# DLRM forward pass: embedding lookups, pairwise interactions and a three-layer MLP

A Trainium2 kernel in raw Bass, and a series of changes to it. Each change is traced through the code, then its result is given.

The batch is cut into macro-tiles of 256 samples, which the tensor, scalar and vector engines walk in the same software-pipelined order: macro-tile m is gathered and multiplied while the tail (pairs and MLP layers) of m - 1 is finished. Twenty features arrive as gathered or loaded rows that the tensor engine transposes into the two `x_ps` banks; the other seven come from matmuls of one-hot matrices `hot`, which the vector engine builds from `ids_all`, with tables kept in SBUF as high and low float32r parts. In the last macro-tile, `EXTRA` of the seven selected features are gathered instead. The scalar engine empties `x_ps` into `x` and `picked`, and the Gram products, pair transposes and three layers follow through `gram_ps` and the tail banks. Everything between engines is ordered by counting semaphores; for the `x_ps` and tail banks, `x_before`, `x_bank_of` and `tail_at` compute the bank and the count from a fixed order of uses.

## The inputs

The reference program's inputs, by name, type and shape:

~~~text
r_dense_features: float32 [2048, 128]
ids: int32 [2048, 26]
tbl_0: float32 [12500, 128]
tbl_1: float32 [1000, 128]
tbl_2: float32 [12500, 128]
tbl_3: float32 [1000, 128]
tbl_4: float32 [125000, 128]
tbl_5: float32 [1000, 128]
tbl_6: float32 [1000, 128]
tbl_7: float32 [1000, 128]
tbl_8: float32 [1000, 128]
tbl_9: float32 [1000, 128]
tbl_10: float32 [12500, 128]
tbl_11: float32 [1000, 128]
tbl_12: float32 [12500, 128]
tbl_13: float32 [1000, 128]
tbl_14: float32 [12500, 128]
tbl_15: float32 [1250, 128]
tbl_16: float32 [1250, 128]
tbl_17: float32 [12500, 128]
tbl_18: float32 [1250, 128]
tbl_19: float32 [1000, 128]
tbl_20: float32 [12500, 128]
tbl_21: float32 [1000, 128]
tbl_22: float32 [12500, 128]
tbl_23: float32 [1250, 128]
tbl_24: float32 [12500, 128]
tbl_25: float32 [1000, 128]
W_top1: float32 [607, 512]
b_top1: float32 [512]
W_top2: float32 [512, 256]
b_top2: float32 [256]
W_top3: float32 [256, 1]
~~~

## The kernel

This version passes the check below.

~~~python
from contextlib import ExitStack
import concourse.bass as bass
from concourse import mybir
F32 = mybir.dt.float32
F32R = mybir.dt.float32r
I32 = mybir.dt.int32
ALU = mybir.AluOpType
ACT = mybir.ActivationFunctionType
P = 128
QUAD = 32
PER = P // QUAD
TILES = 2
BANK = 512
NUM_TABLES = 26
SELECTED = [3, 5, 7, 9, 11, 13, 6]
EXTRA = 4
def runs(features):
    out, i = [], 0
    while i < len(features):
        step = features[i + 1] - features[i] if i + 1 < len(features) else 1
        step = step if step > 0 else 1
        n = 1
        while i + n < len(features) and features[i + n] - features[i + n - 1] == step:
            n += 1
        out.append((i, features[i], step, n))
        i += n
    return out
def dlrm_kernel(nc: bass.Bass, dense, ids, selected_ids, tables, W1, b1, W2, b2, W3, out):
    B, D = dense.shape
    NT = len(tables)
    F = NT + 1
    H1, H2 = W1.shape[1], W2.shape[1]
    PAIRS = F * (F - 1) // 2
    MACRO = TILES * P
    NM = B // MACRO
    KC = next(k for k in range(1, 9) if PAIRS % k == 0 and PAIRS // k <= P)
    KP = PAIRS // KC
    N1, N2 = H1 // P, H2 // P
    GROUPS = MACRO // PER
    first_pair = [f * F - f * (f + 1) // 2 for f in range(F)]
    assert D == P and F <= QUAD and MACRO <= BANK and (N1, N2) == (4, 2)
    NS = len(SELECTED)
    SROWS = tables[SELECTED[0]].shape[0]
    VC = 8
    VK = SROWS // VC
    assert all(tables[f].shape[0] == SROWS for f in SELECTED) and VK * VC == SROWS and VK <= P
    HALF = VC // 2
    ID_PARTS = [range(0, 2), range(2, NS)]
    HOTS = 2
    RAWS = P * QUAD // (VC * D)
    PARTS = ("hi", "lo")
    selected_features = [f + 1 for f in SELECTED]
    gathered_features = [f for f in range(F) if f not in selected_features]
    assert gathered_features[0] == 0
    quads = [gathered_features[i:i + 4] for i in range(0, len(gathered_features), 4)]
    feature_groups = [quads, quads[:-1] + [quads[-1][:2], quads[-1][2:]] if NS % 2 else quads]
    extra_features = selected_features[NS - EXTRA:]
    extra_groups = [extra_features[i:i + 4] for i in range(0, EXTRA, 4)]
    UNIT_BANKS = 2
    PER_BANK = 4
    UNIT = UNIT_BANKS * PER_BANK
    UNITS = P // PER // UNIT
    SW = PER * F
    EARLY = 2
    def is_last(m):
        return isinstance(m, int) and m == NM - 1
    def num_selected(m):
        return NS - EXTRA if is_last(m) else NS
    def groups(m, t):
        return feature_groups[t] + (extra_groups if is_last(m) else [])
    def x_order(m):
        def group(t, g0, g1=None):
            return [("rows", t, g) for g in range(len(groups(m, t)))[g0:g1]]
        def table(*js):
            return [("table", j) for j in js if not is_last(m) and j < num_selected(m + 1)]
        return (group(0, EARLY, 4) + table(0) + group(0, 4) + table(1, 2) + group(1, 0, 4) + table(3)
                + group(1, 4, 5) + table(4) + group(1, 5) + table(5, 6, 7)
                + [("next rows", 0, g) for g in range(EARLY) if not is_last(m)])
    X_USES = len(x_order(0))
    assert X_USES % 2 == 0
    def x_before(m, k, i=None):
        first = NS + EARLY + k - (EXTRA if is_last(m) else 0)
        return m * X_USES + first if i is None else m * (X_USES // 2) + (first + 1 - i) // 2
    def x_use(m, *step):
        if step[:2] == ("rows", 0) and step[2] < EARLY:
            return step[2] - EARLY
        if isinstance(m, int) and m < 0:
            return X_USES - EARLY - NS + step[1]
        return x_order(m).index(step)
    def x_bank_of(m, k):
        return (NS + EARLY + k - (EXTRA if is_last(m) else 0)) % 2
    def x_end(m, t):
        return x_use(m, "rows", t, len(groups(m, t)) - 1) + 1
    assert F % 2 == 1 and 2 * GROUPS == P
    pair_banks = [list(range(f, min(f + 8, F - 1), 2)) for f in range(0, F - 1, 8)]
    Q_CHUNK = len(pair_banks)
    Q_H1 = Q_CHUNK + KC
    Q_H2 = Q_H1 + N1
    Q_Y = Q_H2 + N2
    T_USES = Q_Y + 1
    assert T_USES % 2 == 0
    def tail_at(m, q):
        if is_last(m):
            return q % 4, m * (T_USES // 2) + (q // 4 + 1) if q % 4 < 2 else q // 4
        return q % 2, m * (T_USES // 2) + (q // 2 + 1)
    with ExitStack() as ctx:
        def sb(name, shape, dt=F32):
            return ctx.enter_context(nc.sbuf_tensor(name, shape, dt))
        def ps(name, shape):
            return ctx.enter_context(nc.psum_tensor(name, shape, F32))
        def sem(name):
            return ctx.enter_context(nc.semaphore(name))
        ident = sb("ident", [P, P])
        ids_sb = sb("ids_sb", [P, B // P, NT], I32)
        idx = [sb(f"idx{t}", [P, NT], I32) for t in range(TILES)]
        rows = [sb(f"rows{t}", [P, len(gathered_features), D]) for t in range(TILES)]
        x = [sb(f"x{t}", [D, P, QUAD]) for t in range(TILES)]
        dense_new = sb("dense_new", [D, PER, GROUPS])
        dense_t = [sb(f"dense_t_{part}", [D, PER, GROUPS], F32R) for part in PARTS]
        gram = sb("gram", [P, F, GROUPS])
        pairs = sb("pairs", [GROUPS, PER, PAIRS])
        pairs_t = sb("pairs_t", [KP, 2, KC, MACRO], F32R)
        w1d = [sb(f"w1d_{part}", [P, H1], F32R) for part in PARTS]
        w1p = [sb(f"w1p_{part}", [KP, KC, H1], F32R) for part in PARTS]
        w2 = [sb(f"w2_{part}", [P, N1, H2], F32R) for part in PARTS]
        w3 = sb("w3", [P, N2])
        bias1 = sb("bias1", [P, N1])
        bias2 = sb("bias2", [P, N2])
        h1_new = sb("h1_new", [P, 2, MACRO])
        h1 = sb("h1", [P, 2, N1, MACRO], F32R)
        h2 = sb("h2", [P, N2, MACRO])
        y = sb("y", [GROUPS, NM, PER])
        table_hi = [sb(f"table_hi{j}", [VK, VC, D], F32R) for j in range(NS)]
        table_lo = [sb(f"table_lo{j}", [VK, VC, D], F32R) for j in range(NS)]
        picked = sb("picked", [D, NS, MACRO])
        x_flat = x[1][:].rearrange("d b f -> d (b f)")
        RAW = VC * D
        table_raw = [x_flat[0:VK, i * RAW:(i + 1) * RAW].rearrange("k (c d) -> k c d", c=VC) for i in range(RAWS)]
        w1p_raw = sb("w1p_raw", [KP, KC, H1])
        w2_raw = gram[:].rearrange("p f g -> p (f g)")[:, 0:N1 * H2].rearrange("p (c n) -> p c n", c=N1)
        w1a_raw = h1_new[:].rearrange("p a b -> p (a b)")
        w1b_raw = h2[:].rearrange("p c b -> p (c b)")
        assert N1 * H2 <= F * GROUPS and 2 * MACRO == H1 == N2 * MACRO
        picked_flat = picked[:].rearrange("d j b -> d (j b)")
        extra_at = [(NS - EXTRA) * MACRO + t * EXTRA * D for t in range(TILES)]
        extra_rows = [picked_flat[:, a:a + EXTRA * D].rearrange("p (j d) -> p j d", j=EXTRA) for a in extra_at]
        row_i = sb("row_i", [P, VC], I32)
        row_f = sb("row_f", [P, VC])
        ids_all = sb("ids_all", [P, NS, MACRO], I32)
        hot = [sb(f"hot{i}", [VK, VC, MACRO], F32R) for i in range(HOTS)]
        x_ps = [ps(f"x_ps{i}", [P, 4, P]) for i in range(2)]
        gram_ps = [ps(f"gram_ps{i}", [P, UNIT_BANKS, BANK]) for i in range(2)]
        tail_ps = [ps(f"tail_ps{i}", [P, BANK]) for i in range(2)]
        tail_banks = tail_ps + [b[:].rearrange("p a b -> p (a b)") for b in x_ps]
        ids_loaded = [sem("ids_loaded_first"), sem("ids_loaded_rest")]
        dense_loaded = [sem(f"dense_loaded{t}") for t in range(TILES)]
        weights_loaded = sem("weights_loaded")
        raw_loaded = [sem(f"raw_loaded{i}") for i in range(RAWS)]
        hi_ready = sem("hi_ready")
        lo_ready = sem("lo_ready")
        ids_all_loaded = [sem(f"ids_all_loaded{h}") for h in range(2)]
        iota_ready = sem("iota_ready")
        rows_ready = sem("rows_ready")
        ident_ready = sem("ident_ready")
        pads_ready = sem("pads_ready")
        w_summed = sem("w_summed")
        w_hi_ready = [sem("w_hi_ready_act"), sem("w_hi_ready_dve")]
        w_lo_ready = sem("w_lo_ready")
        idx_ready = sem("idx_ready")
        extra_gathered = [[sem(f"extra_gathered{t}_{g}") for g in range(len(extra_groups))] for t in range(TILES)]
        gathers_begun = sem("gathers_begun")
        gathered = [[sem(f"gathered{t}_{g}") for g in range(len(feature_groups[t]))] for t in range(TILES)]
        hot_ready = sem("hot_ready")
        x_filled = sem("x_filled")
        x_moved = [sem(f"x_moved{i}") for i in range(2)]
        joined = [sem(f"joined{t}") for t in range(TILES)]
        dense_hi_kept = sem("dense_hi_kept")
        dense_kept = sem("dense_kept")
        pairs_hi_moved = sem("pairs_hi_moved")
        h1_moved = sem("h1_moved")
        h1_split = sem("h1_split")
        gram_filled = sem("gram_filled")
        gram_moved = [sem("gram_moved_act"), sem("gram_moved_dve")]
        tail_begun = sem("tail_begun")
        tail_filled = sem("tail_filled")
        tail_moved = [sem(f"tail_moved{i}") for i in range(4)]
        stored = sem("stored")
        def wait_tail_moved(eng, m, q):
            i, n = tail_at(m, q)
            eng.wait_ge(tail_moved[i], n + 1)
        def wait(eng, s, value):
            if not isinstance(value, int) or value > 0:
                eng.wait_ge(s, value)
        block = ctx.enter_context(nc.Block())
        @block.sync
        def _(sp):
            def load_dense(m, t):
                sp.dma_start(rows[t][:, 0, :], dense[bass.ds((m * TILES + t) * P, P), :]).then_inc(dense_loaded[t], 16)
            def load_ids_all(m, h):
                js = slice(ID_PARTS[h][0], ID_PARTS[h][-1] + 1)
                src = selected_ids[js, bass.ds(m * MACRO, MACRO)]
                sp.dma_start(ids_all[:, js, :], src.partition_broadcast(P)).then_inc(ids_all_loaded[h], 16)
            def load_weights():
                sp.dma_start(w1a_raw, W1[0:D, :]).then_inc(weights_loaded, 16)
                sp.dma_start(w1b_raw, W1[D + PAIRS:, :]).then_inc(weights_loaded, 16)
                sp.dma_start(w1p_raw[:],
                             W1[D:D + PAIRS, :].rearrange("(c k) n -> k c n", k=KP)).then_inc(weights_loaded, 16)
                sp.dma_start(w2_raw, W2.rearrange("(c p) n -> p c n", p=P)).then_inc(weights_loaded, 16)
                sp.dma_start(w3[:], W3.rearrange("(c p) o -> p (c o)", p=P),
                             allow_slow_non_contiguous=True).then_inc(weights_loaded, 16)
                sp.dma_start(bias1[:], b1.rearrange("(c p) -> p c", p=P),
                             allow_slow_non_contiguous=True).then_inc(weights_loaded, 16)
                sp.dma_start(bias2[:], b2.rearrange("(c p) -> p c", p=P),
                             allow_slow_non_contiguous=True).then_inc(weights_loaded, 16)
            def load_ids(t0, t1, loaded):
                src = ids[t0 * P:t1 * P, :].rearrange("(t p) f -> p t f", p=P)
                sp.dma_start(ids_sb[:, t0:t1, :], src).then_inc(loaded, 16)
            load_ids(0, TILES, ids_loaded[0])
            load_ids_all(0, 0)
            for j in range(NS):
                if j >= RAWS:
                    sp.wait_ge(hi_ready, j - RAWS + 1)
                    sp.wait_ge(lo_ready, j - RAWS + 1)
                src = tables[SELECTED[j]].rearrange("(k c) d -> k c d", c=VC)
                sp.dma_start(table_raw[j % RAWS], src).then_inc(raw_loaded[j % RAWS], 16)
                if j == 1:
                    load_ids_all(0, 1)
                if j == RAWS - 1:
                    load_ids(TILES, B // P, ids_loaded[1])
                    for t in range(TILES):
                        load_dense(0, t)
                if j == NS - 2:
                    load_weights()
            def next_inputs(m):
                for h in range(2):
                    sp.wait_ge(hot_ready, (m - 1) * (2 * NS) + 2 * (ID_PARTS[h][-1] + 1))
                    load_ids_all(m, h)
                for t in range(TILES):
                    sp.wait_ge(x_filled, x_before(m - 1, x_end(m - 1, t)))
                    load_dense(m, t)
            with sp.Fori(1, NM - 1) as m:
                next_inputs(m)
            next_inputs(NM - 1)
            i, n = tail_at(NM - 1, Q_Y)
            sp.wait_ge(tail_moved[i], n + 1)
            sp.dma_start(out.rearrange("(m g s) o -> g m (s o)", m=NM, s=PER), y[:]).then_inc(stored, 16)
            sp.wait_ge(stored, 16)
        @block.gpsimd
        def _(pool):
            def gather(m, t):
                if isinstance(m, int) and m == 0:
                    pool.wait_ge(ids_loaded[0], 16)
                    ids_t = ids_sb[:, t, :]
                else:
                    pool.wait_ge(idx_ready, (m - 1) * TILES + (t + 1))
                    pool.sem_inc(gathers_begun, 1)
                    ids_t = idx[t]
                for g, features in enumerate(feature_groups[t]):
                    for f in features:
                        if f > 0:
                            gather_table(rows[t][:, gathered_features.index(f), :], f - 1, ids_t, gathered[t][g])
            def gather_table(dst, table, ids_t, done):
                pool.indirect_dma_start(
                    out=dst, out_offset=None, in_=tables[table],
                    in_offset=bass.IndirectOffsetOnAxis(ap=ids_t[:, table:table + 1], axis=0)).then_inc(done, 16)
            def gather_extra(t):
                for g, features in enumerate(extra_groups):
                    for f in features:
                        gather_table(extra_rows[t][:, extra_features.index(f), :], f - 1, idx[t], extra_gathered[t][g])
            pool.iota(row_i[:], pattern=[[1, VC]], base=0, channel_multiplier=VC).then_inc(iota_ready, 1)
            pool.memset(ident[:], 0.0).then_inc(ident_ready, 1)
            pool.wait_ge(ident_ready, 1)
            pool.affine_select(out=ident[:], in_=ident[:], compare_op=ALU.not_equal, fill=1.0, base=0,
                               pattern=[[-1, P]], channel_multiplier=1).then_inc(ident_ready, 1)
            for t in range(TILES):
                gather(0, t)
            with pool.Fori(1, NM - 1) as m:
                for t in range(TILES):
                    gather(m, t)
            gather(NM - 1, 0)
            pool.wait_ge(joined[1], NM - 1)
            pool.sem_inc(gathers_begun, 1)
            gather_extra(0)
            gather(NM - 1, 1)
            gather_extra(1)
        @block.tensor
        def _(pe):
            def x_bank(m, k):
                i = x_bank_of(m, k)
                wait(pe, x_moved[i], x_before(m, k, i))
                return x_ps[i]
            def transposes(m, t, g0, g1):
                for g in range(g0, g1):
                    features = groups(m, t)[g]
                    extra = g - len(feature_groups[t])
                    if extra < 0:
                        pe.wait_ge(gathered[t][g], (m + 1) * 16 * sum(f > 0 for f in features))
                    else:
                        pe.wait_ge(extra_gathered[t][extra], 16 * len(features))
                    if features[0] == 0:
                        pe.wait_ge(dense_loaded[t], (m + 1) * 16)
                    bank = x_bank(m, x_use(m, "rows", t, g))
                    for j, f in enumerate(features):
                        if extra < 0:
                            src = rows[t][:, gathered_features.index(f), :]
                        else:
                            src = extra_rows[t][:, extra_features.index(f), :]
                        last = pe.transpose(bank[:, j, :], src, ident[:])
                    last.then_inc(x_filled, 1)
            def select(m, j):
                if j >= num_selected(m + 1):
                    return
                first = isinstance(m, int) and m < 0
                if first:
                    pe.wait_ge(hi_ready, j + 1)
                bank = x_bank(m, x_use(m, "table", j))[:].rearrange("p a b -> p (a b)")[:, 0:MACRO]
                steps = [(c, part) for c in range(VC) for part in PARTS]
                if first:
                    steps.sort(key=lambda step: step[1])
                for n, (c, part) in enumerate(steps):
                    if c % HALF == 0 and part == "hi":
                        pe.wait_ge(hot_ready, (m + 1) * (2 * NS) + (2 * j + c // HALF + 1))
                    if first and n == VC:
                        pe.wait_ge(lo_ready, j + 1)
                    table = table_hi if part == "hi" else table_lo
                    last = pe.matmul(bank, table[j][:, c, :], hot[j % HOTS][:, c, :],
                                     start=(n == 0), stop=(n == len(steps) - 1))
                last.then_inc(x_filled, 1)
            def gram_products(m, t, u):
                if u == 0:
                    if isinstance(m, int) and m == 0:
                        pe.wait_ge(pads_ready, t + 1)
                    for i in range(2):
                        pe.wait_ge(x_moved[i], x_before(m, x_end(m, t), i))
                    pe.wait_ge(joined[t], m + 1)
                k = t * UNITS + u
                for e in range(2):
                    wait(pe, gram_moved[e], m * (TILES * UNITS) + (k - 1))
                for i in range(UNIT):
                    a = PER * (u * UNIT + i)
                    last = pe.matmul(
                        gram_ps[k % 2][:, i // PER_BANK, (i % PER_BANK) * SW:(i % PER_BANK + 1) * SW],
                        x[t][:, a:a + PER, :], x[t][:, a:a + PER, 0:F], start=True, stop=True)
                last.then_inc(gram_filled, 1)
            def tail_bank(m, q):
                i, n = tail_at(m, q)
                wait(pe, tail_moved[i], n)
                return tail_banks[i]
            def tail_ready(m, q):
                for earlier in range(max(0, q - (4 if is_last(m) else 2)), q):
                    wait_tail_moved(pe, m, earlier)
            def pair_transposes(m, q0, q1):
                if q0 == 0:
                    for e in range(2):
                        pe.wait_ge(gram_moved[e], (m + 1) * (TILES * UNITS))
                for q in range(q0, q1):
                    bank = tail_bank(m, q)
                    for j, f in enumerate(pair_banks[q]):
                        last = pe.transpose(bank[:, j * P:(j + 1) * P],
                                            gram[:, f:f + 2, :].rearrange("p f g -> p (f g)"), ident[:])
                    last.then_inc(tail_filled, 1)
            def chunk_transposes(m, c0, c1):
                for c in range(c0, c1):
                    tail_ready(m, sum(first_pair[fs[0]] < (c + 1) * KP for fs in pair_banks))
                    bank = tail_bank(m, Q_CHUNK + c)
                    pe.sem_inc(tail_begun, 1)
                    for s in range(PER):
                        last = pe.transpose(bank[0:KP, s * GROUPS:(s + 1) * GROUPS],
                                            pairs[:, s, c * KP:(c + 1) * KP], ident[0:GROUPS, 0:GROUPS])
                    last.then_inc(tail_filled, 1)
            def add_product(bank, w, v, start=False, stop=False):
                pe.matmul(bank, w[0], v[0], start=start, stop=False)
                pe.matmul(bank, w[0], v[1], start=False, stop=False)
                return pe.matmul(bank, w[1], v[0], start=False, stop=stop)
            def layer1(m, n):
                bank = tail_bank(m, Q_H1 + n)[:, 0:MACRO]
                cols = slice(n * P, (n + 1) * P)
                pe.wait_ge(dense_kept, m + 1)
                add_product(bank, [w[:, cols] for w in w1d], [v[:].rearrange("p s g -> p (s g)") for v in dense_t],
                            start=True)
                for c in range(KC):
                    wait_tail_moved(pe, m, Q_CHUNK + c)
                    last = add_product(bank, [w[:, c, cols] for w in w1p], [pairs_t[:, i, c, :] for i in range(2)],
                                       stop=(c == KC - 1))
                last.then_inc(tail_filled, 1)
            def layer2(m, n):
                bank = tail_bank(m, Q_H2 + n)[:, 0:MACRO]
                cols = slice(n * P, (n + 1) * P)
                for c in range(N1):
                    pe.wait_ge(h1_split, 1 + m * N1 + (c + 1))
                    last = add_product(bank, [w[:, c, cols] for w in w2], [h1[:, i, c, :] for i in range(2)],
                                       start=(c == 0), stop=(c == N1 - 1))
                last.then_inc(tail_filled, 1)
            def layer3(m):
                tail_ready(m, Q_Y)
                bank = tail_bank(m, Q_Y)
                for s in range(PER):
                    for c in range(N2):
                        last = pe.matmul(bank[0:GROUPS, s:s + 1], h2[:, c, s * GROUPS:(s + 1) * GROUPS],
                                         w3[:, c:c + 1], start=(c == 0), stop=(c == N2 - 1))
                last.then_inc(tail_filled, 1)
            def macro_tile(m, before, ahead):
                transposes(m, 0, EARLY, 3)
                if before:
                    pair_transposes(m - 1, 0, 1)
                transposes(m, 0, 3, 4)
                if before:
                    pair_transposes(m - 1, 1, 2)
                if ahead:
                    select(m, 0)
                if before:
                    pair_transposes(m - 1, 2, Q_CHUNK)
                transposes(m, 0, 4, len(groups(m, 0)))
                if ahead:
                    select(m, 1)
                if before:
                    chunk_transposes(m - 1, 0, 2)
                if ahead:
                    select(m, 2)
                gram_products(m, 0, 0)
                if before:
                    chunk_transposes(m - 1, 2, KC)
                for u in range(1, UNITS):
                    transposes(m, 1, u - 1, u)
                    gram_products(m, 0, u)
                    if before:
                        layer1(m - 1, u - 1)
                transposes(m, 1, 3, 4)
                if ahead:
                    select(m, 3)
                if before:
                    layer1(m - 1, 3)
                transposes(m, 1, 4, 5)
                if ahead:
                    select(m, 4)
                transposes(m, 1, 5, len(feature_groups[1]))
                if before:
                    layer2(m - 1, 0)
                transposes(m, 1, len(feature_groups[1]), len(groups(m, 1)))
                if is_last(m):
                    layer2(m - 1, 1)
                gram_products(m, 1, 0)
                if before and not is_last(m):
                    layer2(m - 1, 1)
                gram_products(m, 1, 1)
                if ahead:
                    select(m, 5)
                if before:
                    layer3(m - 1)
                if ahead:
                    select(m, 6)
                gram_products(m, 1, 2)
                if ahead:
                    select(m, 7)
                if not is_last(m):
                    transposes(m + 1, 0, 0, 1)
                gram_products(m, 1, 3)
                if not is_last(m):
                    transposes(m + 1, 0, 1, EARLY)
            for j in range(NS):
                select(-1, j)
            pe.wait_ge(ident_ready, 2)
            transposes(0, 0, 0, EARLY)
            macro_tile(0, False, True)
            pe.wait_ge(w_lo_ready, 3)
            with pe.Fori(1, NM - 2) as m:
                macro_tile(m, True, True)
            macro_tile(NM - 2, True, True)
            macro_tile(NM - 1, True, False)
            pair_transposes(NM - 1, 0, Q_CHUNK)
            chunk_transposes(NM - 1, 0, KC)
            for n in range(N1):
                layer1(NM - 1, n)
            for n in range(N2):
                layer2(NM - 1, n)
            layer3(NM - 1)
        def gram_quadrants(copy, e, k):
            for s in (2 * e, 2 * e + 1):
                rows_s = slice(QUAD * s, QUAD * (s + 1))
                src = gram_ps[k % 2][rows_s, :, 0:PER_BANK * SW]
                src = src.rearrange("p b (i s f) -> p b i s f", s=PER, f=F)[:, :, :, s, :]
                dst = gram[rows_s, :, k * UNIT:(k + 1) * UNIT]
                last = copy(dst.rearrange("p f (b i) -> p b i f", b=UNIT_BANKS), src)
            return last
        def pair_columns(copy, m, q):
            for j, f0 in enumerate(pair_banks[q]):
                for i in range(2):
                    f = f0 + i
                    block_f = tail_banks[tail_at(m, q)[0]][i * GROUPS:(i + 1) * GROUPS, j * P:(j + 1) * P]
                    n = F - 1 - f
                    last = copy(pairs[:, :, first_pair[f]:first_pair[f] + n],
                                block_f.rearrange("p (s f) -> p s f", f=QUAD)[:, :, f + 1:F])
            return last
        @block.scalar
        def _(act):
            def copy(dst, src):
                return act.activation(dst, src, ACT.Copy)
            def transposes(m, t, g0, g1):
                for g in range(g0, g1):
                    features = groups(m, t)[g]
                    k = x_use(m, "rows", t, g)
                    bank = x_bank_of(m, k)
                    act.wait_ge(x_filled, x_before(m, k + 1))
                    if g == 0:
                        wait(act, dense_kept, m)
                        copy(dense_new[:, :, t * QUAD:(t + 1) * QUAD],
                             x_ps[bank][:, 0, :].rearrange("p (g s) -> p s g", s=PER))
                    for i, f, step, n in runs(features):
                        last = copy(x[t][:, :, f:f + (n - 1) * step + 1:step],
                                    x_ps[bank][:, i:i + n, :].rearrange("p f b -> p b f"))
                    last.then_inc(x_moved[bank], 1)
                    if g == len(feature_groups[t]) - 1 and not is_last(m):
                        index(m + 1, t)
            def index(m, t):
                copy(idx[t][:], ids_sb[:, m * TILES + t, :]).then_inc(idx_ready, 1)
            def select(m, j):
                if j >= num_selected(m + 1):
                    return
                if not (isinstance(m, int) and m < 0):
                    act.wait_ge(joined[1], m + 1)
                k = x_use(m, "table", j)
                bank = x_bank_of(m, k)
                act.wait_ge(x_filled, x_before(m, k + 1))
                src = x_ps[bank][:].rearrange("p a b -> p (a b)")[:, 0:MACRO]
                copy(picked[:, j, :], src).then_inc(x_moved[bank], 1)
            def join(m, t):
                wait(act, gram_filled, (m - 1) * (TILES * UNITS) + (t + 1) * UNITS)
                for i in range(2):
                    act.wait_ge(x_moved[i], x_before(m, -EARLY, i))
                for i, f, step, n in runs(selected_features[:num_selected(m)]):
                    last = copy(x[t][:, :, f:f + (n - 1) * step + 1:step],
                                picked[:, i:i + n, t * P:(t + 1) * P].rearrange("p f b -> p b f"))
                last.then_inc(joined[t], 1)
            def keep_dense(m):
                for t in range(TILES):
                    k = x_use(m, "rows", t, 0)
                    act.wait_ge(x_moved[x_bank_of(m, k)], x_before(m, k + 1, x_bank_of(m, k)))
                copy(dense_t[0][:], dense_new[:]).then_inc(dense_hi_kept, 1)
            def gram_products(m, t, u):
                k = t * UNITS + u
                act.wait_ge(gram_filled, m * (TILES * UNITS) + (k + 1))
                gram_quadrants(copy, 0, k).then_inc(gram_moved[0], 1)
            def pair_transposes(m, q):
                act.wait_ge(tail_filled, m * T_USES + (q + 1))
                pair_columns(copy, m, q).then_inc(tail_moved[tail_at(m, q)[0]], 1)
            def chunk_transposes(m, c0, c1):
                for c in range(c0, c1):
                    q = Q_CHUNK + c
                    act.wait_ge(tail_filled, m * T_USES + (q + 1))
                    copy(pairs_t[:, 0, c, :], tail_banks[tail_at(m, q)[0]][0:KP, 0:MACRO]).then_inc(pairs_hi_moved, 1)
            def layer1(m, n):
                q = Q_H1 + n
                act.wait_ge(tail_filled, m * T_USES + (q + 1))
                act.wait_ge(h1_split, m * N1 + n)
                bank = tail_at(m, q)[0]
                src = tail_banks[bank][:, 0:MACRO]
                act.activation(h1_new[:, n % 2, :], src, ACT.Relu, bias=bias1[:, n:n + 1]).then_inc(h1_moved, 1)
                act.activation(h1[:, 0, n, :], src, ACT.Relu, bias=bias1[:, n:n + 1]).then_inc(tail_moved[bank], 1)
            def layer2(m, n):
                q = Q_H2 + n
                act.wait_ge(tail_filled, m * T_USES + (q + 1))
                bank = tail_at(m, q)[0]
                act.activation(h2[:, n, :], tail_banks[bank][:, 0:MACRO], ACT.Relu,
                               bias=bias2[:, n:n + 1]).then_inc(tail_moved[bank], 1)
            def layer3(m):
                act.wait_ge(tail_filled, m * T_USES + (Q_Y + 1))
                bank = tail_at(m, Q_Y)[0]
                copy(y[:, m, :], tail_banks[bank][0:GROUPS, 0:PER]).then_inc(tail_moved[bank], 1)
            def macro_tile(m, before, ahead):
                transposes(m, 0, EARLY, 3)
                if before:
                    pair_transposes(m - 1, 0)
                transposes(m, 0, 3, 4)
                if not before:
                    act.wait_ge(lo_ready, NS)
                join(m, 1)
                if ahead:
                    select(m, 0)
                if before:
                    pair_transposes(m - 1, 2)
                transposes(m, 0, 4, len(groups(m, 0)))
                if ahead:
                    select(m, 1)
                if before:
                    chunk_transposes(m - 1, 0, 2)
                if ahead:
                    select(m, 2)
                if not before:
                    act.wait_ge(w_lo_ready, 1)
                gram_products(m, 0, 0)
                if before:
                    chunk_transposes(m - 1, 2, KC)
                for u in range(1, UNITS):
                    transposes(m, 1, u - 1, u)
                    gram_products(m, 0, u)
                    if before:
                        layer1(m - 1, u - 1)
                transposes(m, 1, 3, 4)
                if ahead:
                    select(m, 3)
                if before:
                    layer1(m - 1, 3)
                else:
                    copy(w1p[0][:], w1p_raw[:]).then_inc(w_hi_ready[0], 1)
                transposes(m, 1, 4, 5)
                if ahead:
                    select(m, 4)
                transposes(m, 1, 5, len(feature_groups[1]))
                if before:
                    layer2(m - 1, 0)
                transposes(m, 1, len(feature_groups[1]), len(groups(m, 1)))
                if is_last(m):
                    layer2(m - 1, 1)
                gram_products(m, 1, 0)
                keep_dense(m)
                if before and not is_last(m):
                    layer2(m - 1, 1)
                gram_products(m, 1, 1)
                if ahead:
                    select(m, 5)
                if before:
                    layer3(m - 1)
                if ahead:
                    select(m, 6)
                gram_products(m, 1, 2)
                if ahead:
                    select(m, 7)
                    join(m + 1, 0)
                if not is_last(m):
                    transposes(m + 1, 0, 0, 1)
                gram_products(m, 1, 3)
                if not is_last(m):
                    transposes(m + 1, 0, 1, EARLY)
            act.nop().then_inc(tail_moved[0], 1)
            for j in range(NS):
                act.wait_ge(raw_loaded[j % RAWS], 16 * (j // RAWS + 1))
                copy(table_hi[j][:], table_raw[j % RAWS]).then_inc(hi_ready, 1)
                if j > 0:
                    select(-1, j - 1)
            act.wait_ge(weights_loaded, 16 * 7)
            copy(w2[0][:], w2_raw).then_inc(w_hi_ready[0], 1)
            select(-1, NS - 1)
            act.wait_ge(ids_loaded[1], 16)
            join(0, 0)
            transposes(0, 0, 0, EARLY)
            macro_tile(0, False, True)
            act.wait_ge(w_lo_ready, 3)
            with act.Fori(1, NM - 2) as m:
                macro_tile(m, True, True)
            macro_tile(NM - 2, True, True)
            macro_tile(NM - 1, True, False)
            for q in range(0, Q_CHUNK, 2):
                pair_transposes(NM - 1, q)
            chunk_transposes(NM - 1, 0, KC)
            for n in range(N1):
                layer1(NM - 1, n)
            for n in range(N2):
                layer2(NM - 1, n)
            layer3(NM - 1)
        @block.vector
        def _(dve):
            def copy(dst, src):
                return dve.tensor_copy(dst, src)
            def low_part(lo, whole, hi):
                return dve.tensor_tensor(lo, whole, hi.bitcast(F32), ALU.subtract)
            def selected(m, j):
                if isinstance(m, int) and m == 0:
                    return j + 1
                return x_before(m - 1, x_use(m - 1, "table", j) + 1)
            def build_hot(m, j, c0=0, c1=VC):
                if j >= num_selected(m):
                    return
                if c0 == 0:
                    dve.wait_ge(ids_all_loaded[0 if j in ID_PARTS[0] else 1], (m + 1) * 16)
                    if j >= HOTS:
                        dve.wait_ge(x_filled, selected(m, j - HOTS))
                    elif not (isinstance(m, int) and m == 0):
                        dve.wait_ge(x_filled, selected(m - 1, NS - 1 - (NS - 1 - j) % HOTS))
                for c in range(c0, c1):
                    last = dve.tensor_scalar(hot[j % HOTS][:, c, :], ids_all[0:VK, j, :],
                                             row_f[0:VK, c:c + 1], None, ALU.is_equal)
                    if c % HALF == HALF - 1:
                        last.then_inc(hot_ready, 1)
            def keep_dense(m):
                dve.wait_ge(dense_hi_kept, m + 1)
                low_part(dense_t[1][:], dense_new[:], dense_t[0][:]).then_inc(dense_kept, 1)
            def gram_products(m, k):
                dve.wait_ge(gram_filled, m * (TILES * UNITS) + (k + 1))
                gram_quadrants(copy, 1, k).then_inc(gram_moved[1], 1)
            def pair_transposes(m, q):
                dve.wait_ge(tail_filled, m * T_USES + (q + 1))
                pair_columns(copy, m, q).then_inc(tail_moved[tail_at(m, q)[0]], 1)
            def chunk_transposes(m, c0, c1):
                for c in range(c0, c1):
                    q = Q_CHUNK + c
                    dve.wait_ge(pairs_hi_moved, m * KC + (c + 1))
                    bank = tail_at(m, q)[0]
                    low_part(pairs_t[:, 1, c, :], tail_banks[bank][0:KP, 0:MACRO],
                             pairs_t[:, 0, c, :]).then_inc(tail_moved[bank], 1)
            def layer1(m, n):
                dve.wait_ge(h1_moved, m * N1 + (n + 1))
                wait_tail_moved(dve, m, Q_H1 + n)
                low_part(h1[:, 1, n, :], h1_new[:, n % 2, :], h1[:, 0, n, :]).then_inc(h1_split, 1)
            def macro_tile(m, before, ahead):
                hots = build_hot if ahead else lambda *a: None
                hots(m + 1, 0, 0, HALF)
                if before:
                    gram_products(m - 1, TILES * UNITS - 1)
                hots(m + 1, 0, HALF, VC)
                hots(m + 1, 1, 0, HALF)
                if before:
                    pair_transposes(m - 1, 1)
                hots(m + 1, 1, HALF, VC)
                if before:
                    pair_transposes(m - 1, 3)
                hots(m + 1, 2)
                if before:
                    chunk_transposes(m - 1, 0, 2)
                else:
                    split_layer2()
                gram_products(m, 0)
                if before:
                    chunk_transposes(m - 1, 2, KC)
                gram_products(m, 1)
                if before:
                    layer1(m - 1, 0)
                hots(m + 1, 3, 0, HALF)
                gram_products(m, 2)
                if before:
                    layer1(m - 1, 1)
                hots(m + 1, 3, HALF, VC)
                gram_products(m, 3)
                if before:
                    layer1(m - 1, 2)
                hots(m + 1, 4)
                if before:
                    layer1(m - 1, 3)
                else:
                    split_layer1()
                hots(m + 1, 5, 0, HALF)
                gram_products(m, UNITS)
                keep_dense(m)
                hots(m + 1, 5, HALF, VC)
                gram_products(m, UNITS + 1)
                hots(m + 1, 6)
                hots(m + 1, 7)
                gram_products(m, UNITS + 2)
            def split_layer2():
                dve.wait_ge(w_hi_ready[0], 1)
                low_part(w2[1][:], w2_raw, w2[0][:]).then_inc(w_lo_ready, 1)
                dve.wait_ge(w_lo_ready, 1)
            def split_layer1():
                dve.wait_ge(lo_ready, NS)
                dve.memset(x[1][:, :, F:QUAD], 0.0).then_inc(pads_ready, 1)
                dve.tensor_tensor(w1a_raw, w1a_raw, w1b_raw, ALU.add).then_inc(w_summed, 1)
                dve.wait_ge(w_summed, 1)
                copy(w1d[0][:], w1a_raw).then_inc(w_hi_ready[1], 1)
                dve.wait_ge(w_hi_ready[0], 2)
                low_part(w1p[1][:], w1p_raw[:], w1p[0][:]).then_inc(w_lo_ready, 1)
                dve.wait_ge(w_hi_ready[1], 1)
                low_part(w1d[1][:], w1a_raw, w1d[0][:]).then_inc(w_lo_ready, 1)
            dve.nop().then_inc(tail_moved[1], 1)
            dve.nop().then_inc(h1_split, 1)
            dve.memset(x[0][:, :, F:QUAD], 0.0).then_inc(pads_ready, 1)
            dve.wait_ge(iota_ready, 1)
            copy(row_f[:], row_i[:]).then_inc(rows_ready, 1)
            dve.wait_ge(rows_ready, 1)
            def split_table(j):
                dve.wait_ge(hi_ready, j + 1)
                low_part(table_lo[j][:], table_raw[j % RAWS], table_hi[j][:]).then_inc(lo_ready, 1)
            for j in range(HOTS):
                build_hot(0, j)
            for j in range(HOTS):
                split_table(j)
            for j in range(HOTS, NS):
                build_hot(0, j)
                split_table(j)
            macro_tile(0, False, True)
            with dve.Fori(1, NM - 2) as m:
                macro_tile(m, True, True)
            macro_tile(NM - 2, True, True)
            macro_tile(NM - 1, True, False)
            gram_products(NM - 1, TILES * UNITS - 1)
            for q in range(1, Q_CHUNK, 2):
                pair_transposes(NM - 1, q)
            chunk_transposes(NM - 1, 0, KC)
            for n in range(N1):
                layer1(NM - 1, n)
_INS = (["r_dense_features", "ids"] + [f"tbl_{f}" for f in range(NUM_TABLES)]
        + ["W_top1", "b_top1", "W_top2", "b_top2", "W_top3"])
def kernel(**inputs):
    import numpy as _np
    import concourse.bacc as _bacc
    from concourse import mybir as _mybir
    from concourse.bass_utils import run_bass_kernel_spmd as _run
    nc = _bacc.Bacc("TRN2", target_bir_lowering=False, num_devices=1)
    given = {name: _np.ascontiguousarray(inputs[name]) for name in _INS}
    given["selected_ids"] = _np.ascontiguousarray(given["ids"].T[SELECTED])
    arrays, aps = {}, {}
    for name, a in given.items():
        arrays[f"in_{name}_dram"] = a
        aps[name] = nc.dram_tensor(f"in_{name}_dram", a.shape, _mybir.dt.from_np(a.dtype), kind="ExternalInput").ap()
    batch = inputs["r_dense_features"].shape[0]
    out = nc.dram_tensor("out_0_dram", (batch, 1), _mybir.dt.float32, kind="ExternalOutput").ap()
    dlrm_kernel(nc, aps["r_dense_features"], aps["ids"], aps["selected_ids"],
                [aps[f"tbl_{f}"] for f in range(NUM_TABLES)],
                aps["W_top1"], aps["b_top1"], aps["W_top2"], aps["b_top2"], aps["W_top3"], out)
    r = _run(nc, [arrays], core_ids=[0])
    return r.results[0]["out_0_dram"]
~~~

## The check

Each version is built for the chip and then run in the instruction-level simulator with its race detector on. The run must end, and the outputs must be finite and agree with the reference within bounds. A version can fail by a data race (a PSUM bank conflict among them), a semaphore race, a deadlock, NaN or inf, wrong values, a read of memory that it has not written, or a refusal by the build. The simulator fills memory that was never written with NaN and refuses most reads of bytes that still belong to an earlier tile.

## Change 1, to the kernel above

~~~diff
--- before.py
+++ after.py
@@ -13,7 +13,7 @@
 BANK = 512
 NUM_TABLES = 26
 SELECTED = [3, 5, 7, 9, 11, 13, 6]
-EXTRA = 4
+EXTRA = 3
 def runs(features):
     out, i = [], 0
     while i < len(features):
@@ -47,6 +47,7 @@
     HALF = VC // 2
     ID_PARTS = [range(0, 2), range(2, NS)]
     HOTS = 2
+    HELP = 2
     RAWS = P * QUAD // (VC * D)
     PARTS = ("hi", "lo")
     selected_features = [f + 1 for f in SELECTED]
@@ -145,6 +146,8 @@
         extra_at = [(NS - EXTRA) * MACRO + t * EXTRA * D for t in range(TILES)]
         extra_rows = [picked_flat[:, a:a + EXTRA * D].rearrange("p (j d) -> p j d", j=EXTRA) for a in extra_at]
         row_i = sb("row_i", [P, VC], I32)
+        row_neg = sb("row_neg", [P, VC])
+        distance = sb("distance", [VK, HELP, MACRO])
         row_f = sb("row_f", [P, VC])
         ids_all = sb("ids_all", [P, NS, MACRO], I32)
         hot = [sb(f"hot{i}", [VK, VC, MACRO], F32R) for i in range(HOTS)]
@@ -171,6 +174,9 @@
         gathers_begun = sem("gathers_begun")
         gathered = [[sem(f"gathered{t}_{g}") for g in range(len(feature_groups[t]))] for t in range(TILES)]
         hot_ready = sem("hot_ready")
+        hot_helped = sem("hot_helped")
+        row_neg_ready = sem("row_neg_ready")
+        distance_ready = sem("distance_ready")
         x_filled = sem("x_filled")
         x_moved = [sem(f"x_moved{i}") for i in range(2)]
         joined = [sem(f"joined{t}") for t in range(TILES)]
@@ -320,6 +326,8 @@
                 for n, (c, part) in enumerate(steps):
                     if c % HALF == 0 and part == "hi":
                         pe.wait_ge(hot_ready, (m + 1) * (2 * NS) + (2 * j + c // HALF + 1))
+                    if first and n == VC - HELP:
+                        pe.wait_ge(hot_helped, j + 1)
                     if first and n == VC:
                         pe.wait_ge(lo_ready, j + 1)
                     table = table_hi if part == "hi" else table_lo
@@ -631,10 +639,27 @@
                 gram_products(m, 1, 3)
                 if not is_last(m):
                     transposes(m + 1, 0, 1, EARLY)
+            def help_hot(j):
+                act.wait_ge(ids_all_loaded[0 if j in ID_PARTS[0] else 1], 16)
+                if j > 0:
+                    act.wait_ge(hot_helped, j)
+                if j >= HOTS:
+                    act.wait_ge(x_filled, j - HOTS + 1)
+                for i in range(HELP):
+                    c = VC - HELP + i
+                    last = act.activation(distance[:, i, :], ids_all[0:VK, j, :], ACT.Abs, bias=row_neg[0:VK, c:c + 1])
+                last.then_inc(distance_ready, 1)
+                act.wait_ge(distance_ready, j + 1)
+                act.activation(hot[j % HOTS][:, VC - HELP:, :], distance[:], ACT.Relu, bias=1.0,
+                               scale=-1.0).then_inc(hot_helped, 1)
             act.nop().then_inc(tail_moved[0], 1)
+            act.wait_ge(iota_ready, 1)
+            act.activation(row_neg[:], row_i[:], ACT.Copy, scale=-1.0).then_inc(row_neg_ready, 1)
+            act.wait_ge(row_neg_ready, 1)
             for j in range(NS):
                 act.wait_ge(raw_loaded[j % RAWS], 16 * (j // RAWS + 1))
                 copy(table_hi[j][:], table_raw[j % RAWS]).then_inc(hi_ready, 1)
+                help_hot(j)
                 if j > 0:
                     select(-1, j - 1)
             act.wait_ge(weights_loaded, 16 * 7)
@@ -676,10 +701,11 @@
                         dve.wait_ge(x_filled, selected(m, j - HOTS))
                     elif not (isinstance(m, int) and m == 0):
                         dve.wait_ge(x_filled, selected(m - 1, NS - 1 - (NS - 1 - j) % HOTS))
-                for c in range(c0, c1):
+                helped = HELP if isinstance(m, int) and m == 0 else 0
+                for c in range(c0, min(c1, VC - helped)):
                     last = dve.tensor_scalar(hot[j % HOTS][:, c, :], ids_all[0:VK, j, :],
                                              row_f[0:VK, c:c + 1], None, ALU.is_equal)
-                    if c % HALF == HALF - 1:
+                    if c in (HALF - 1, VC - 1 - helped):
                         last.then_inc(hot_ready, 1)
             def keep_dense(m):
                 dve.wait_ge(dense_hi_kept, m + 1)
~~~

The change lowers EXTRA to 3 and has the scalar engine, through help_hot, build the last HELP chunks of each hot buffer for the first macro-tile. Two things are to be checked: whether the x_ps bank and count arithmetic in x_before and x_bank_of holds with three extra features, and whether help_hot has finished reading ids_all before load_ids_all overwrites it.

`X_USES` is 3 + 6 + 7 + 2 = 18: row groups of both tiles, tables and next rows. In macro-tile NM - 2, `num_selected(m + 1)` is 4, so three uses fall away, and for the last macro-tile `x_before` and `x_bank_of` subtract the same 3. An odd number flips the bank of the later uses, but the tensor and scalar engines both take it from `x_bank_of`, and `(first + 1 - i) // 2` counts bank i at either parity. The bank arithmetic holds.

For m = 1, `next_inputs` reloads rows 2 to 6 of `ids_all` after `sp.wait_ge(hot_ready, ...)` at 14. All 14 increments come from the vector engine. Before the last one, `build_hot(0, 6)` waited for `x_filled` at 5, hence for `hot_helped` at 5, and `split_table(5)` waited for `hi_ready` at 6. The copy behind that sixth increment stands ahead of `help_hot(5)` on the scalar engine.

So the `ACT.Abs` reads of row 5, and those of row 6, are ordered before the DMA's write by no line. The next macro-tile's ids can land under a read: a data race on `ids_all`.

Verdict: it fails with a data race.

Result: the version failed with a data race.

~~~text
RaceCondition: Single-core race (core 0)
WRITE(ids_all) without proper synchronization with prior op READ(ids_all) which is Activation instruction #28, but this WRITE is only synchronized with Activation instructions through #26. The current op is SDMA packets on HWDGE queue of SP (qSPDynamicHW) engines 0,1,2,3,4,5,6,7,8,9,10,11,12,13,14,15 (#21 on engine 0).
Prior Instruction I-2454 : ACT Activation out=[dt.float32@distance_set+256:[[512, 125], [1, 256]]] in=[dt.int32@ids_all_set+1280:[[1792, 125], [1, 256]], dt.float32@row_neg_set+7:[[8, 125], [1, 1]], 1, 0] func=ActivationFunctionType.Abs  update:S[distance_ready]++1
[cut]
~~~

## Change 2, to the kernel above

~~~diff
--- before.py
+++ after.py
@@ -13,7 +13,7 @@
 BANK = 512
 NUM_TABLES = 26
 SELECTED = [3, 5, 7, 9, 11, 13, 6]
-EXTRA = 4
+EXTRA = 2
 def runs(features):
     out, i = [], 0
     while i < len(features):
@@ -47,6 +47,7 @@
     HALF = VC // 2
     ID_PARTS = [range(0, 2), range(2, NS)]
     HOTS = 2
+    HELP = 2
     RAWS = P * QUAD // (VC * D)
     PARTS = ("hi", "lo")
     selected_features = [f + 1 for f in SELECTED]
@@ -145,6 +146,8 @@
         extra_at = [(NS - EXTRA) * MACRO + t * EXTRA * D for t in range(TILES)]
         extra_rows = [picked_flat[:, a:a + EXTRA * D].rearrange("p (j d) -> p j d", j=EXTRA) for a in extra_at]
         row_i = sb("row_i", [P, VC], I32)
+        row_neg = sb("row_neg", [P, VC])
+        distance = sb("distance", [VK, HELP, MACRO])
         row_f = sb("row_f", [P, VC])
         ids_all = sb("ids_all", [P, NS, MACRO], I32)
         hot = [sb(f"hot{i}", [VK, VC, MACRO], F32R) for i in range(HOTS)]
@@ -171,6 +174,9 @@
         gathers_begun = sem("gathers_begun")
         gathered = [[sem(f"gathered{t}_{g}") for g in range(len(feature_groups[t]))] for t in range(TILES)]
         hot_ready = sem("hot_ready")
+        hot_helped = sem("hot_helped")
+        row_neg_ready = sem("row_neg_ready")
+        distance_ready = sem("distance_ready")
         x_filled = sem("x_filled")
         x_moved = [sem(f"x_moved{i}") for i in range(2)]
         joined = [sem(f"joined{t}") for t in range(TILES)]
@@ -234,6 +240,7 @@
             def next_inputs(m):
                 for h in range(2):
                     sp.wait_ge(hot_ready, (m - 1) * (2 * NS) + 2 * (ID_PARTS[h][-1] + 1))
+                    sp.wait_ge(hot_helped, ID_PARTS[h][-1] + 1)
                     load_ids_all(m, h)
                 for t in range(TILES):
                     sp.wait_ge(x_filled, x_before(m - 1, x_end(m - 1, t)))
@@ -320,6 +327,8 @@
                 for n, (c, part) in enumerate(steps):
                     if c % HALF == 0 and part == "hi":
                         pe.wait_ge(hot_ready, (m + 1) * (2 * NS) + (2 * j + c // HALF + 1))
+                    if first and n == VC - HELP:
+                        pe.wait_ge(hot_helped, j + 1)
                     if first and n == VC:
                         pe.wait_ge(lo_ready, j + 1)
                     table = table_hi if part == "hi" else table_lo
@@ -631,10 +640,27 @@
                 gram_products(m, 1, 3)
                 if not is_last(m):
                     transposes(m + 1, 0, 1, EARLY)
+            def help_hot(j):
+                act.wait_ge(ids_all_loaded[0 if j in ID_PARTS[0] else 1], 16)
+                if j > 0:
+                    act.wait_ge(hot_helped, j)
+                if j >= HOTS:
+                    act.wait_ge(x_filled, j - HOTS + 1)
+                for i in range(HELP):
+                    c = VC - HELP + i
+                    last = act.activation(distance[:, i, :], ids_all[0:VK, j, :], ACT.Abs, bias=row_neg[0:VK, c:c + 1])
+                last.then_inc(distance_ready, 1)
+                act.wait_ge(distance_ready, j + 1)
+                act.activation(hot[j % HOTS][:, VC - HELP:, :], distance[:], ACT.Relu, bias=1.0,
+                               scale=-1.0).then_inc(hot_helped, 1)
             act.nop().then_inc(tail_moved[0], 1)
+            act.wait_ge(iota_ready, 1)
+            act.activation(row_neg[:], row_i[:], ACT.Copy, scale=-1.0).then_inc(row_neg_ready, 1)
+            act.wait_ge(row_neg_ready, 1)
             for j in range(NS):
                 act.wait_ge(raw_loaded[j % RAWS], 16 * (j // RAWS + 1))
                 copy(table_hi[j][:], table_raw[j % RAWS]).then_inc(hi_ready, 1)
+                help_hot(j)
                 if j > 0:
                     select(-1, j - 1)
             act.wait_ge(weights_loaded, 16 * 7)
@@ -676,10 +702,11 @@
                         dve.wait_ge(x_filled, selected(m, j - HOTS))
                     elif not (isinstance(m, int) and m == 0):
                         dve.wait_ge(x_filled, selected(m - 1, NS - 1 - (NS - 1 - j) % HOTS))
-                for c in range(c0, c1):
+                helped = HELP if isinstance(m, int) and m == 0 else 0
+                for c in range(c0, min(c1, VC - helped)):
                     last = dve.tensor_scalar(hot[j % HOTS][:, c, :], ids_all[0:VK, j, :],
                                              row_f[0:VK, c:c + 1], None, ALU.is_equal)
-                    if c % HALF == HALF - 1:
+                    if c in (HALF - 1, VC - 1 - helped):
                         last.then_inc(hot_ready, 1)
             def keep_dense(m):
                 dve.wait_ge(dense_hi_kept, m + 1)
~~~

The change lowers EXTRA to 2, has the scalar engine build the last HELP chunks of each first hot buffer in help_hot, and adds a hot_helped wait in next_inputs. Two things are to be checked: whether every read of ids_all by both builders precedes its reload by load_ids_all, and whether hot_ready still advances twice per table when build_hot stops at VC - helped.

`help_hot(j)` reads row j of `ids_all` in two `ACT.Abs` instructions; the second increments `distance_ready`, and the `ACT.Relu` that increments `hot_helped` follows a wait for it. The scalar queue is strict FIFO (the Trainium skill, "PSUM — Partial Sum Buffer"), so `hot_helped` at j + 1 covers every scalar read through row j. `next_inputs` waits for 2 before rows 0 and 1, and for 7 before rows 2 to 6; seven calls supply 7. The vector engine's reads are covered by `hot_ready` at 4 and 14 for m = 1. Every read precedes its reload.

With `helped` at 2, c runs from 0 to 5 and `c in (HALF - 1, VC - 1 - helped)` is met at 3 and 5; later macro-tiles meet it at 3 and 7. That is two increments per table, 14 for each macro-tile before the last.

Chunks 6 and 7 have their own wait, `hot_helped` at j + 1 before n = 6. From j = 2, `help_hot` waits for `x_filled` at j - 1, so the buffer's former reader is done. Relu of 1 - |id - row| is 1 at equality and 0 at every other integer.

Verdict: it passes the check.

Result: the version passed the check.

## Change 3, on top of change 2

~~~diff
--- before.py
+++ after.py
@@ -13,7 +13,7 @@
 BANK = 512
 NUM_TABLES = 26
 SELECTED = [3, 5, 7, 9, 11, 13, 6]
-EXTRA = 2
+EXTRA = 4
 def runs(features):
     out, i = [], 0
     while i < len(features):
@@ -240,7 +240,6 @@
             def next_inputs(m):
                 for h in range(2):
                     sp.wait_ge(hot_ready, (m - 1) * (2 * NS) + 2 * (ID_PARTS[h][-1] + 1))
-                    sp.wait_ge(hot_helped, ID_PARTS[h][-1] + 1)
                     load_ids_all(m, h)
                 for t in range(TILES):
                     sp.wait_ge(x_filled, x_before(m - 1, x_end(m - 1, t)))
~~~

The change raises EXTRA to 4 and removes the wait on hot_helped from next_inputs. Two things are to be checked: whether the reads of ids_all by help_hot are ordered before load_ids_all writes the next macro-tile's ids, and whether the x_filled and x_moved counts of the last macro-tile agree across engines with four extra features.

`help_hot(j)` reads `ids_all[0:VK, j, :]` on the scalar engine and reports through `distance_ready` and `hot_helped`. Before the ids reloads, `next_inputs` now waits only for `hot_ready`, which the vector engine alone increments: 14 for m = 1 before rows 2 to 6 are overwritten. What the vector engine had itself awaited by then is `x_filled` at 5 in `build_hot(0, 6)`, behind which stands `hot_helped` at 5, and `hi_ready` at 6 in `split_table(5)`. That covers `help_hot(0)` to `help_hot(4)` and the copy into `table_hi[5]`. The two `ACT.Abs` reads of row 5 come after that copy, and row 6 is later still, so the DMA's write to `ids_all` is unordered against them.

With EXTRA at 4, macro-tile NM - 2 has 14 uses instead of 18, and `x_before` subtracts 4 for the last one. The four extra features form one group per tile. Both engines loop to `len(groups(m, t))`, so each group gives one `x_filled` from the tensor engine and one `x_moved` from the scalar engine, and these counts agree.

The reload for m = 1 meets the race on row 5 long before the last macro-tile.

Verdict: it fails with a data race.

Result: the version failed with a data race.

~~~text
RaceCondition: Single-core race (core 0)
WRITE(ids_all) without proper synchronization with prior op READ(ids_all) which is Activation instruction #28, but this WRITE is only synchronized with Activation instructions through #26. The current op is SDMA packets on HWDGE queue of SP (qSPDynamicHW) engines 0,1,2,3,4,5,6,7,8,9,10,11,12,13,14,15 (#21 on engine 0).
Prior Instruction I-2443 : ACT Activation out=[dt.float32@distance_set+256:[[512, 125], [1, 256]]] in=[dt.int32@ids_all_set+1280:[[1792, 125], [1, 256]], dt.float32@row_neg_set+7:[[8, 125], [1, 1]], 1, 0] func=ActivationFunctionType.Abs  update:S[distance_ready]++1
[cut]
~~~

## Change 4, to the kernel above

~~~diff
--- before.py
+++ after.py
@@ -368,29 +368,32 @@
                         last = pe.transpose(bank[0:KP, s * GROUPS:(s + 1) * GROUPS],
                                             pairs[:, s, c * KP:(c + 1) * KP], ident[0:GROUPS, 0:GROUPS])
                     last.then_inc(tail_filled, 1)
-            def add_product(bank, w, v, start=False, stop=False):
-                pe.matmul(bank, w[0], v[0], start=start, stop=False)
-                pe.matmul(bank, w[0], v[1], start=False, stop=False)
-                return pe.matmul(bank, w[1], v[0], start=False, stop=stop)
+            def product(bank, operands):
+                for n, (w, v, ready) in enumerate(operands):
+                    ready()
+                    for a, b in ((0, 0), (0, 1), (1, 0)):
+                        last = pe.matmul(bank, w[a], v[b], start=(n == a == b == 0),
+                                         stop=(n == len(operands) - 1 and a == 1))
+                last.then_inc(tail_filled, 1)
             def layer1(m, n):
+                def dense_ready():
+                    pe.wait_ge(dense_kept, m + 1)
+                def chunk_ready(c):
+                    wait_tail_moved(pe, m, Q_CHUNK + c)
                 bank = tail_bank(m, Q_H1 + n)[:, 0:MACRO]
                 cols = slice(n * P, (n + 1) * P)
-                pe.wait_ge(dense_kept, m + 1)
-                add_product(bank, [w[:, cols] for w in w1d], [v[:].rearrange("p s g -> p (s g)") for v in dense_t],
-                            start=True)
-                for c in range(KC):
-                    wait_tail_moved(pe, m, Q_CHUNK + c)
-                    last = add_product(bank, [w[:, c, cols] for w in w1p], [pairs_t[:, i, c, :] for i in range(2)],
-                                       stop=(c == KC - 1))
-                last.then_inc(tail_filled, 1)
+                operands = [([w[:, cols] for w in w1d], [v[:].rearrange("p s g -> p (s g)") for v in dense_t],
+                             dense_ready)]
+                operands += [([w[:, c, cols] for w in w1p], [pairs_t[:, i, c, :] for i in range(2)],
+                              lambda c=c: chunk_ready(c)) for c in range(KC)]
+                product(bank, operands)
             def layer2(m, n):
+                def hidden_ready(c):
+                    pe.wait_ge(h1_split, m * N1 + (c + 2))
                 bank = tail_bank(m, Q_H2 + n)[:, 0:MACRO]
                 cols = slice(n * P, (n + 1) * P)
-                for c in range(N1):
-                    pe.wait_ge(h1_split, 1 + m * N1 + (c + 1))
-                    last = add_product(bank, [w[:, c, cols] for w in w2], [h1[:, i, c, :] for i in range(2)],
-                                       start=(c == 0), stop=(c == N1 - 1))
-                last.then_inc(tail_filled, 1)
+                product(bank, [([w[:, c, cols] for w in w2], [h1[:, i, c, :] for i in range(2)],
+                                lambda c=c: hidden_ready(c)) for c in range(N1)])
             def layer3(m):
                 tail_ready(m, Q_Y)
                 bank = tail_bank(m, Q_Y)
~~~

The change replaces add_product with product, which walks a list of operand pairs, calls a ready function before each, and increments tail_filled at the end. Two things are to be checked: whether start is set on exactly the first matmul of each accumulation and stop on the last, and whether each ready function waits for the same dense_kept, tail_moved or h1_split count its operands need.

`product` runs the pairs (0, 0), (0, 1), (1, 0) for each operand entry, the three products that `add_product` issued. `n == a == b == 0` is a chained comparison, true only where all three are 0, and `stop` needs the last entry with a at 1, which only the third pair has. `layer1` has 1 + KC = 4 entries and `layer2` has N1 = 4, so each accumulation is 12 matmuls with `start` on the first and `stop` on the twelfth. The first must clear the bank's written bits and the others must accumulate, as the Trainium skill states in "PSUM — Partial Sum Buffer"; that holds. `tail_filled` rises once per call.

`dense_ready` waits for `dense_kept` at m + 1, which the write of the low part raises. `chunk_ready(c)` waits for `tail_moved` of use `Q_CHUNK + c`, raised by the low write of `pairs_t`. `hidden_ready(c)` waits for `h1_split` at 4m + c + 2: one from the opening nop plus 4m + c + 1 splits.

`lambda c=c` fixes each index, `ready()` precedes its three matmuls, and `tail_bank` still waits before `product` begins. Operands and bank are ready at every matmul.

Verdict: it passes the check.

Result: the version passed the check.

## Change 5, on top of change 2

~~~diff
--- before.py
+++ after.py
@@ -13,7 +13,7 @@
 BANK = 512
 NUM_TABLES = 26
 SELECTED = [3, 5, 7, 9, 11, 13, 6]
-EXTRA = 2
+EXTRA = 3
 def runs(features):
     out, i = [], 0
     while i < len(features):
@@ -660,7 +660,6 @@
             for j in range(NS):
                 act.wait_ge(raw_loaded[j % RAWS], 16 * (j // RAWS + 1))
                 copy(table_hi[j][:], table_raw[j % RAWS]).then_inc(hi_ready, 1)
-                help_hot(j)
                 if j > 0:
                     select(-1, j - 1)
             act.wait_ge(weights_loaded, 16 * 7)
~~~

The change raises EXTRA from 2 to 3 and removes the call of help_hot from the scalar engine's table loop. Two things are to be checked: whether hot_helped reaches the counts awaited in select and next_inputs, and whether the x_ps bank order from x_bank_of matches between the tensor and scalar engines with three extra features.

`hot_helped` has one source, the `ACT.Relu` in `help_hot`. With the call gone nothing issues that instruction, and the count stays 0. On the tensor engine `select(-1, 0)` finds `hi_ready` at 1 and `hot_ready` at 2, issues six matmuls, and at `n == VC - HELP` waits for `hot_helped` at 1. Its `x_filled` increment sits on the sixteenth matmul and is never issued.

The scalar engine copies tables 0 and 1 and then, in `select(-1, 0)`, waits for `x_filled` at 1. The vector engine builds and splits tables 0 and 1 and stops in `build_hot(0, 2)` on the same count. The sync engine stops at j = 6, where `hi_ready` must be 3 and is 2. The gather for m = 1 waits for `idx_ready`, which the scalar engine would raise later. No engine can move. Two further faults lie behind this: `build_hot` leaves chunks 6 and 7 unwritten, and `next_inputs` awaits `hot_helped` at 2 and 7.

With EXTRA at 3, both engines take the bank from `x_bank_of`, which subtracts the same 3 as `x_before`, so the `x_ps` order agrees. The kernel deadlocks in its prologue.

Verdict: it deadlocks.

Result: the version deadlocked.

~~~text
DeadlockException: Deadlock detected!
simulate(): machine quiescent with 44 timeline(s) still parked — deadlock:
  core 0 I-2407: parked on SemWait { wait: SyncWait { sync_type: semaphore, id: 140, ant_name: Some("x_filled"), wait_mode: sem_ge_imm, wait_value: Some(1), wait_reg: None }, receive_overhead_ns: 8 }
  core 0 I-2409: parked on DeviceAcquire { device: Engine { engine: Activation, component: WAIT_STAGE }, role: OTHER, parts: DeviceParts { mask: 65535, mode: 0 } }
  core 0 I-2411: parked on DeviceAcquire { device: Engine { engine: Activation, component: WAIT_STAGE }, role: OTHER, parts: DeviceParts { mask: 65535, mode: 0 } }
  core 0 I-2413: parked on DeviceAcquire { device: Engine { engine: Activation, component: WAIT_STAGE }, role: OTHER, parts: DeviceParts { mask: 65535, mode: 0 } }
[cut]
~~~

## Change 6, on top of change 2

~~~diff
--- before.py
+++ after.py
@@ -235,7 +235,7 @@
                     load_ids(TILES, B // P, ids_loaded[1])
                     for t in range(TILES):
                         load_dense(0, t)
-                if j == NS - 2:
+                if j == NS - 1:
                     load_weights()
             def next_inputs(m):
                 for h in range(2):
~~~

The change moves the call of load_weights from the iteration NS - 2 of the table-loading loop to NS - 1, after the last table load. Two things are to be checked: whether the scalar engine can satisfy every wait the sync engine meets before load_weights without itself needing weights_loaded, and whether w2_raw, w1a_raw and w1b_raw are loaded before gram, h1_new and h2 take their later contents.

Before `load_weights` the sync engine now also passes the waits of j = 6: `hi_ready` at 3 and `lo_ready` at 3. The third `hi_ready` is the scalar engine's copy of table 2, which follows `help_hot(1)` and `select(-1, 0)`; these need tables, ids and `x_filled` at 1. The third `lo_ready` follows `build_hot(0, 2)`, which needs the same count. `act.wait_ge(weights_loaded, 16 * 7)` stands after the scalar loop over all seven tables, and table 6 is issued before the weights. No wait closes a circle.

The seven weight DMAs add 16 each, and the scalar engine waits for all 112, the full count that the Trainium skill requires in "DMA: Bandwidth & Descriptors". Only then is `w2_raw` copied. The vector engine's `split_layer2` waits for that copy; its own `gram` writes follow it, and the scalar engine waits for `w_lo_ready` at 1 before writing `gram`.

`split_layer1` reads `w1a_raw` and `w1b_raw` afterwards. The scalar engine waits for `w_lo_ready` at 3 before the macro-tile that first writes `h1_new` and `h2`. Each raw weight is loaded and consumed before its buffer is reused.

Verdict: it passes the check.

Result: the version passed the check.
